# A change to a kernel

A Trainium2 kernel in raw Bass. Each change is traced through the code before it is run; then its result is given, and at the end why.

## The inputs

From the reference program:

~~~python
kernel_name = 'mk_seq_postln_d1_jaxref_r4_720aa2'
~~~

The reference program's inputs, by name, type and shape:

~~~text
L0_attn_x: float32 [8, 512, 256]
L0_attn_Wqkv: float32 [768, 256]
L0_attn_bqkv: float32 [768]
L0_attn_Wout: float32 [256, 256]
L0_attn_bout: float32 [256]
L0_attn_Wimp: float32 [1, 256]
L0_attn_bimp: float32 [1]
L0_attn_Walpha: float32 [16, 256]
L0_attn_balpha: float32 [16]
L0_attn_spike_threshold: float32 []
L0_attn_log_k: float32 [16]
L0_attn_qk_scale: float32 []
L0_ffn_ln1_g: float32 [256]
L0_ffn_ln1_b: float32 [256]
L0_ffn_ln2_g: float32 [256]
L0_ffn_ln2_b: float32 [256]
L0_ffn_Wq: float32 [256, 256]
L0_ffn_Wk: float32 [256, 256]
L0_ffn_Wv: float32 [256, 256]
L0_ffn_Wo: float32 [256, 256]
L0_ffn_Wg: float32 [256, 8]
L0_ffn_W1: float32 [8, 256, 1024]
L0_ffn_b1: float32 [8, 1024]
L0_ffn_W2: float32 [8, 1024, 256]
L0_ffn_b2: float32 [8, 256]
~~~

## The kernel

This version passes the check below. Parts that the changes do not touch are left out, as marked.

~~~python
from contextlib import ExitStack
from math import factorial, log
import concourse.bass as bass
from concourse import mybir
ALU = mybir.AluOpType
ACT = mybir.ActivationFunctionType
AX = mybir.AxisListType
F32 = mybir.dt.float32
F16 = mybir.dt.float16
BF16 = mybir.dt.bfloat16
P = 128
EPS = 1e-5
# ... lines 13 to 20 left out
def build(nc, a, out):
    x_d = a["L0_attn_x"]
    B, T, C = x_d.shape
    H = a["L0_attn_log_k"].shape[0]
    D = C // H
    E, _, F = a["L0_ffn_W1"].shape
    NT = T // P
    N = B * NT
    CH = C // P
    FC = F // P
    HPC = H // CH
    G = 4
    NG = H // G
# ... lines 34 to 36 left out
    WCOL = QKW + VAI
    W = [P * (i + 1) for i in range(NT)]
    OFF = {3: 0, 2: 512, 0: 896, 1: 1024}
    SW = sum(W)
    REGIONS = [[3], [2, 0], [1]]
# ... lines 42 to 51 stand in the diff
        def sb(ctx, name, shape, dt=F32):
            return ctx.enter_context(nc.sbuf_tensor(name, shape, dt))
        X = sb(top, "X", [P, N, C])
        ident = sb(top, "ident", [P, P])
        identb = sb(top, "identb", [P, P], BF16)
        epsc = sb(top, "epsc", [P, 1])
        mis = top.enter_context(nc.psum_tensor("misc", [P, 512], F32))
        setup_pool = sem("setup_pool")
        passed = sem("passed")
        with ExitStack() as ctx:
            SUB = 4
            GROUPS = B * NG
            HEADS = B * H
# ... lines 65 to 70 left out
            POS = {0: (0, 0), 1: (512, 0), 3: (896, 384), 2: (1024, 0)}
            WT = sb(ctx, "WT", [P, CH, WCOL])
            WOT = sb(ctx, "WOT", [P, CH, C])
            mask = sb(ctx, "mask", [P, P], BF16)
            identh = sb(ctx, "identh", [P, P], F16)
            shiftc = sb(ctx, "shiftc", [P, P], F16)
            bias = sb(ctx, "bias", [P, WCOL])
# ... lines 78 to 82 left out
            XR = sb(ctx, "XRa", [P, NT, C])
# ... lines 84 to 98 left out
            VS = sb(ctx, "VSa", [P, 2, NT, H, 32])
# ... lines 100 to 105 left out
            Y = sb(ctx, "Y", [P, 2, NT, C])
# ... lines 107 to 113 left out
            SeP = [ctx.enter_context(nc.psum_tensor(f"SeP{i}", [P, 512], F32)) for i in range(2)]
            tP = [ctx.enter_context(nc.psum_tensor(f"tPa{i}", [P, 512], F32)) for i in range(2)]
            avP = ctx.enter_context(nc.psum_tensor("avP", [P, 512], F32))
            planes_d = nc.dram_tensor("planes_a_scratch", [2, 2, 4 * CH, P, T], F16, kind="Internal").ap()
            WL = PT[:, :, :].rearrange("p g w -> p (g w)")
            WQR = WL[:, 0:6 * C].rearrange("p (r c) -> p r c", r=6)
            WOR = WL[:, 6 * C:8 * C].rearrange("p (r c) -> p r c", r=2)
# ... lines 121 to 193 left out
                    def chain(ins):
                        step[0] += 1
                        ins.then_inc(dve_a0, 1)
                        dve.wait_ge(dve_a0, step[0])
# ... lines 198 to 243 left out
            se_full = sem("se_full")
            comb_ready = sem("comb_ready")
# ... lines 246 to 289 left out
            with nc.Block() as block:
# ... lines 291 to 387 left out
                def _(act):
                    act.preload_act_table_set("natural_log_exp_and_others")
                    for n in range(BEGIN, END):
# ... lines 391 to 401 left out
                        if t < 3 and 0 <= h < HEADS:
# ... lines 403 to 405 left out
                            at, w = [(0, 512), (512, 512), (1024, 256)][t]
# ... lines 407 to 409 left out
                        if 0 <= h < HEADS:
# ... lines 411 to 415 left out
                            act.activation(w, w, ACT.Square, bias=gsc[:, b % 2, 1, i, hh:hh + 1],
                                           scale=gsc[:, b % 2, 0, i, hh:hh + 1]).then_inc(hyp_ready, 1)
# ... lines 418 to 436 left out
                        if b is not None:
                            act.wait_ge(pb_out, nth["a", 0, b] + 1)
                            act.activation(AI[:, 1, :, :], AI[:, 0, :, :], ACT.Exp, scale=-1.0).then_inc(ea_ready, 1)
# ... lines 440 to 445 left out
                        if b is not None:
                            act.wait_ge(var_ready, b + 1)
                            act.activation(sd[:, 0, :], mv[:, :, 1], ACT.Sqrt, bias=epsc[:, :]).then_inc(sd_ready, 1)
# ... lines 449 to 452 left out
                def _(pe):
                    def op(h, o, lo, hi):
                        j = h % G
                        depth = R3 + 1 if o >= 2 else R3
                        return STG[64 * (j % 2):64 * (j % 2) + depth, (h // G) % STGS, o, j // 2, lo:hi]
# ... lines 458 to 462 left out
                    def output_rows(i, b, r):
                        for k in range(CH):
                            mm = pe.matmul(mis[:, r * C:(r + 1) * C], YT[:, k, (2 * i + r) * P:(2 * i + r + 1) * P],
                                           WOT[:, k, :], start=(k == 0), stop=(k == CH - 1))
# ... lines 467 to 472 stand in the diff
                                pe.wait_ge(staged[(s // G) % STGS], 320 * (s // G // STGS + 1))
                            if rc >= 2:
                                pe.wait_ge(ln_ready, rc - 1)
                            at = 0
                            for i in REGIONS[t]:
                                mm = pe.matmul(mP[rc % 2][:, at:at + W[i]], op(s, 2, i * P, (i + 1) * P), op(s, 3, 0, W[i]),
# ... lines 479 to 482 left out
                        if t < 3 and 0 <= h < HEADS:
# ... lines 484 to 489 left out
                            for k in ([0], [1, 3], [2])[t]:
                                at = POS[k][1]
                                for i in range(k, NT):
                                    pe.matmul(tP[xc % 2][:, at + (i - k) * P:at + (i - k + 1) * P],
                                              YZ[:, h % NYZ, OFF[i] + k * P:OFF[i] + (k + 1) * P], ident[:, :],
                                              is_transpose=True, start=first, stop=False)
                                    first = False
                            for k in ([0], [1, 3], [2])[t]:
                                at = POS[k][1]
                                mm = pe.matmul(tP[xc % 2][:, at:at + T - k * P], shiftc[:, :],
# ... lines 500 to 514 stand in the diff
                                continue
                            b = g // NG
# ... lines 517 to 522 left out
                            for j in range(G):
                                at = POS[k][0]
# ... lines 525 to 578 left out
                def _(dve):
                    step = [0]
                    def chain(ins):
                        step[0] += 1
                        ins.then_inc(dve_a, 1)
                        dve.wait_ge(dve_a, step[0])
# ... lines 585 to 723 left out
        with ExitStack() as ctx:
# ... lines 725 to 748 left out
            Y = sb(ctx, "Yb", [P, 2, NT, C])
# ... lines 750 to 759 left out
            planes_d = nc.dram_tensor("planes_scratch", [2, 2, 2 * CH, P, T], F16, kind="Internal").ap()
# ... lines 761 to 763 left out
            bank = [mis, ctx.enter_context(nc.psum_tensor("bankb", [P, 512], F32))]
            b_loaded = sem("b_loaded")
            b_set = sem("b_set")
            zeroed = sem("zeroed")
# ... lines 768 to 820 left out
            with nc.Block() as block:
                @block.sync
                def _(sp):
# ... lines 824 to 833 left out
                    for n in range(BEGIN, END):
# ... lines 835 to 853 left out
                        for half in range(2):
                            b = at_batch(n, -5, 2 + 8 * half)
                            if b is not None:
# ... lines 857 to 860 left out
                                par = half
                                for jj, planes in [(0, (0, 0)), (1, (0, 1)), (2, (1, 0))]:
                                    for qk in range(2):
                                        src = planes_d[b % 2, planes[qk], 2 * qk:2 * qk + 2].rearrange("c (hh r d) t -> r d (c hh) t", r=2, d=D)
# ... lines 865 to 871 stand in the diff
                            sp.dma_start(x2_d[b], RS[:, :, :]).then_inc(stored_x, 16)
                    sp.wait_ge(stored_x, 16 * B)
                    sp.wait_ge(zeroed, 16)
                @block.gpsimd
                def _(pool):
                    pool.memset(VS[:, :, :, :, :].rearrange("p s i h d -> p (s i h) d")[:, :, D:32], 0.0).then_inc(b_set, 1)
                    pool.memset(Z[:, :], 0.0).then_inc(b_set, 1)
# ... lines 879 to 883 left out
                    for n in range(BEGIN, END):
# ... lines 885 to 892 left out
                        for u in range(2 * CH):
                            b = at_batch(n, -8 + u // 2, 4 + 3 * (u % 2))
                            if b is not None:
# ... lines 896 to 900 left out
                                pool.tensor_tensor(LO[:, u, :], QF[:, u, :], HI[:, u, :], ALU.subtract).then_inc(blo, 1)
# ... lines 902 to 982 left out
                    def turned(dst, rows, k):
                        for i in range(NT):
                            mm = pe.transpose(dst[:, i * P:(i + 1) * P], rows(i)[:, k * P:(k + 1) * P], ident[:, :])
                        return mm
# ... lines 987 to 1081 left out
                def _(dve):
                    steps = [0]
                    def chain(ins):
                        steps[0] += 1
                        ins.then_inc(dve_b, 1)
                        dve.wait_ge(dve_b, steps[0])
# ... lines 1088 to 1095 left out
                    for n in range(BEGIN, END):
# ... lines 1097 to 1114 left out
                        if g is not None:
                            dve.wait_ge(yr_full, g + 1)
                            b, at = g // NG, G * (g % NG) * D
# ... lines 1118 to 1121 left out
                            dve.tensor_tensor(Y[:, b % 2, :, at:at + G * D].rearrange("p i (j d) -> p i j d", d=D), av[:, :, :, 0:D],
                                              rin[:, :, :].unsqueeze(3).broadcast_to([P, NT, G, D]), ALU.mult).then_inc(by_ready, 1)
                        for i in range(NT):
                            b = at_batch(n, -15, 2 * i)
                            if b is not None:
                                ins = stats(0, X[:, NT * b + i, :], i)
                                if i == NT - 1:
                                    ins.then_inc(var1, 1)
# ... lines 1130 to 1135 left out
                        for i in range(NT):
                            b = at_batch(n, 20 + i // 2, 4 * (i % 2) + (3 if i < 2 else 2))
                            if b is not None:
                                dve.wait_ge(x2_ready, 2 * b + i // RT + 1)
                                ins = stats(1, X2[:, i, :], i)
                                if i == NT - 1:
                                    ins.then_inc(var2, 1)
                        b = at_batch(n, 22, 2)
                        if b is not None:
                            dve.wait_ge(sd2, b + 1)
                            if b >= 1:
# ... lines 1147 to 1196 stand in the diff
            sel_ready = sem("sel_ready")
            rank_full = sem("rank_full")
            parts_ready = sem("parts_ready")
            idx_ready = sem("idx_ready")
# ... lines 1201 to 1211 stand in the diff
            gathered = [sem(f"gathered{i}") for i in range(RG)]
            xb_loaded = [sem(f"xb_loaded{i}") for i in range(RG)]
            z_ready = sem("z_ready")
            var3 = sem("var3")
            sd3 = sem("sd3")
# ... lines 1217 to 1251 stand in the diff
                        sp.dma_start(XB[:, n % RG, :], x2_d[n // NT, :, n % NT, :]).then_inc(xb_loaded[n % RG], 16)
                        if n >= 2:
                            sp.wait_ge(o_ready, n - 1)
                            sp.dma_start(out_t[(n - 2) // NT, :, (n - 2) % NT, :], ZO[:, n % 2, :]).then_inc(o_stored[n % 2], 16)
                    for n in range(N - 2, N):
                        sp.wait_ge(o_ready, n + 1)
                        sp.dma_start(out_t[n // NT, :, n % NT, :], ZO[:, n % 2, :]).then_inc(o_stored[n % 2], 16)
                    for s in range(2):
                        sp.wait_ge(o_stored[s], 16 * N // 2)
                @block.gpsimd
# ... lines 1262 to 1274 stand in the diff
                            pool.indirect_dma_start(out=xs_d.rearrange("s p c -> (s p) c"),
# ... lines 1276 to 1282 stand in the diff
                        for k, dst in enumerate((Y1, Y2)):
                            pool.indirect_dma_start(out=dst[:, n % RG, :], out_offset=None,
                                                    in_=ys_d.rearrange("s p c -> (s p) c"),
                                                    in_offset=bass.IndirectOffsetOnAxis(ap=idx[:, k, n:n + 1], axis=0)).then_inc(gathered[n % RG], 16)
                @block.scalar
# ... lines 1288 to 1389 stand in the diff
                    def chain(ins):
                        step[0] += 1
# ... lines 1392 to 1416 stand in the diff
                    chain(dve.tensor_reduce(vec[1], tmp[1], AX.X, ALU.add))
                    chain(dve.reciprocal(vec[2], vec[1]))
                    chain(dve.tensor_tensor(tmp[2], tmp[1], over_e(vec[2]), ALU.mult))
                    def prefix(src, bufs, n, at):
                        d, turn = 1, 0
                        while d < n:
                            dst = bufs[turn]
                            chain(dve.tensor_copy(at(dst, 0, d), at(src, 0, d)))
                            chain(dve.tensor_tensor(at(dst, d, n), at(src, d, n), at(src, 0, n - d), ALU.add))
                            src, turn, d = dst, 1 - turn, 2 * d
# ... lines 1427 to 1438 left out
                    dve.sem_inc(sel_ready, 1)
# ... lines 1440 to 1443 left out
                    dve.wait_ge(rank_full, 1)
                    dve.wait_ge(cst, 7)
                    tot = tmp[0]
# ... lines 1447 to 1460 stand in the diff
                        chain(dve.tensor_reduce(vec[5], tmp[3], AX.X, ALU.add))
                        chain(dve.tensor_copy(idx[:, k, :], vec[5]))
                    chain(dve.tensor_tensor(cmp_s, tilen[:, :].unsqueeze(2).broadcast_to([P, SLOTS, E]),
                                            ev[4].unsqueeze(1).broadcast_to([P, SLOTS, E]), ALU.is_ge))
                    count = HT[:, 1, E * SLOTS:E * SLOTS + SLOTS]
# ... lines 1466 to 1485 stand in the diff
                        dve.wait_ge(xb_loaded[n % RG], 16 * (n // RG + 1))
                        chain(dve.scalar_tensor_tensor(XB[:, n % RG, :], z, gate[:, 0, n:n + 1], XB[:, n % RG, :], ALU.mult, ALU.add))
                        if n >= 2:
                            dve.wait_ge(o_stored[n % 2], 16 * (n // 2))
                        chain(dve.scalar_tensor_tensor(ZO[:, n % 2, :], Y2[:, n % RG, :], gate[:, 1, n:n + 1], XB[:, n % RG, :],
                                                       ALU.mult, ALU.add))
                        dve.sem_inc(z_ready, 1)
# ... lines 1493 to 1497 left out
                        dve.tensor_scalar(ZO[:, n % 2, :], ZO[:, n % 2, :], mv[:, n % 2, 0:1], sd[:, n % 2, 1:2],
                                          ALU.subtract, ALU.mult).then_inc(o_ready, 1)
# ... lines 1500 to 1515 left out
~~~

## The check

Each version is built for the chip and then run in the instruction-level simulator with its race detector on. The run must end, and the outputs must be finite and agree with the reference within bounds. A version can fail by a data race, a semaphore race, a deadlock, NaN or inf, wrong values, a read of memory that it has not written, or a refusal by the build. The simulator fills memory that was never written with NaN and refuses most reads of bytes that still belong to an earlier tile. The race detector takes semaphore waits and drains, with what follows from them, as order. Queue order serves between TensorE's matmuls and transposes, except in the row-tile case below; on another engine it does not order a compute instruction's write after an earlier compute instruction's read, whatever the distance. It also counts as data races, when nothing orders them, two engines on one PSUM bank and 32-partition quadrant, reads included; two matmuls from different row tiles of one tiling mode into one bank and quadrant; and two Pool instructions in which different Q7 cores both read or both write the same 16 partitions, the cores being counted from each operand's start partition. A wait on an engine's compute instruction covers its earlier compute instructions. Most reads of SBUF or PSUM bytes last written under another tensor's name are refused, padding included.

## Change 1, to the kernel above

~~~diff
--- before.py
+++ after.py
@@ -42,10 +42,11 @@
     assert D == 16 and NT == 4 and T == 512 and H == 16 and C == 256 and SW == 1280
     x_t = x_d.rearrange("b (t p) c -> b p t c", p=P)
     out_t = out.rearrange("b (t p) c -> b p t c", p=P)
-    SLOTS = 2 * N + E
+    ROWS = 2 * P
+    SLOTS = N + E - 1
     x2_d = nc.dram_tensor("x2_scratch", [B, P, NT, C], F32, kind="Internal").ap()
-    xs_d = nc.dram_tensor("rows_scratch", [SLOTS, P, C], F32, kind="Internal").ap()
-    ys_d = nc.dram_tensor("results_scratch", [SLOTS, P, C], F32, kind="Internal").ap()
+    xs_d = nc.dram_tensor("rows_scratch", [2 * SLOTS, P, C], F32, kind="Internal").ap()
+    ys_d = nc.dram_tensor("results_scratch", [2 * SLOTS, P, C], F32, kind="Internal").ap()
     with ExitStack() as top:
         def sem(name):
             return top.enter_context(nc.semaphore(name))
@@ -467,6 +468,15 @@
                         return mm
                     for n in range(BEGIN, END):
                         s, t = n // SUB, n % SUB
+                        h = s - 3
+                        if 0 <= h < HEADS:
+                            i = NT - 1 - t
+                            tc = NT * h + t
+                            if tc >= 2:
+                                pe.wait_ge(comb_ready, tc - 1)
+                            pe.matmul(SeP[tc % 2][:, 0:W[i]], op(h, 0, i * P, (i + 1) * P), op(h, 1, 0, W[i]), start=True, stop=False)
+                            mm = pe.matmul(SeP[tc % 2][:, i * P:W[i]], identb[:, :], mask[:, :], start=False, stop=True)
+                            mm.then_inc(se_full, 1)
                         if t < 3 and 0 <= s < HEADS:
                             rc = 3 * s + t
                             if t == 0 and s % G == 0:
@@ -500,15 +510,6 @@
                                                DG[:, h % 2, k:NT, :].rearrange("p i q -> p (i q)"), start=False,
                                                stop=(k == (0, 3, 2)[t]))
                             mm.then_inc(tp_full, 1)
-                        h = s - 3
-                        if 0 <= h < HEADS:
-                            i = NT - 1 - t
-                            tc = NT * h + t
-                            if tc >= 2:
-                                pe.wait_ge(comb_ready, tc - 1)
-                            pe.matmul(SeP[tc % 2][:, 0:W[i]], op(h, 0, i * P, (i + 1) * P), op(h, 1, 0, W[i]), start=True, stop=False)
-                            mm = pe.matmul(SeP[tc % 2][:, i * P:W[i]], identb[:, :], mask[:, :], start=False, stop=True)
-                            mm.then_inc(se_full, 1)
                         for k in range(NT):
                             g = at_group(n, SUB * 9 + k)
                             if g is None:
@@ -865,7 +866,7 @@
                                         dst = 64 * par + D * jj
                                         sp.dma_start(STG[dst:dst + D, b % 2, qk, :, :], src[par]).then_inc(staged[b % 2], 16)
                                 if b == 0 and half == 1:
-                                    sp.dma_start(xs_d.rearrange("s p c -> p s c"), Z[:, :].unsqueeze(1).broadcast_to([P, SLOTS, C])).then_inc(zeroed, 16)
+                                    sp.dma_start(xs_d.rearrange("s p c -> p s c"), Z[:, :].unsqueeze(1).broadcast_to([P, 2 * SLOTS, C])).then_inc(zeroed, 16)
                         b = at_batch(n, 21, 6)
                         if b is not None:
                             sp.wait_ge(rs_ready, 2 * b + 2)
@@ -1147,50 +1148,65 @@
                                 dve.wait_ge(xn2, NT * b)
                             scales(1).then_inc(nr2, 1)
         with ExitStack() as ctx:
-            W1S = sb(ctx, "W1S", [P, E, CH, F])
-            W2S = sb(ctx, "W2S", [P, E, FC, C])
-            w1_loaded = sem("w1_loaded")
-            HS = sb(ctx, "HS", [P, 2, F])
-            HT = sb(ctx, "HT", [P, 2, F])
-            B1S = sb(ctx, "B1S", [3, E * F], BF16)
+            SCALE = 128.0
+            STGW = 4
+            CHUNKS = 2 * E
+            PER_E = CH * F
+            W1H = sb(ctx, "W1H", [P, E * PER_E], F16)
+            W1L = sb(ctx, "W1L", [P, E * PER_E], F16)
+            W2H = sb(ctx, "W2H", [P, E * PER_E], F16)
+            with ExitStack() as early:
+                HS = sb(early, "HS", [P, 2, F])
+                HT = sb(early, "HT", [P, 2, F])
+            W2L = sb(ctx, "W2L", [P, E * PER_E], F16)
+            B1T = sb(ctx, "B1T", [P, E * FC])
             B2S = sb(ctx, "B2S", [3, E * C], BF16)
             tri = sb(ctx, "tri", [P, P], BF16)
             ones = sb(ctx, "ones", [P, P], BF16)
             selb = sb(ctx, "selb", [P, N * E], BF16)
-            keys = sb(ctx, "keys", [P, N])
+            KEYS = N // 2
+            keys = sb(ctx, "keys", [P, KEYS])
             tilen = sb(ctx, "tilen", [P, SLOTS])
-            intsc = sb(ctx, "intsc", [P, N + SLOTS], mybir.dt.int32)
+            intsc = sb(ctx, "intsc", [P, KEYS + SLOTS], mybir.dt.int32)
             idx = sb(ctx, "idx", [P, 2, N], mybir.dt.uint32)
             expert = sb(ctx, "expert", [P, SLOTS], mybir.dt.int32)
             gate = sb(ctx, "gate", [P, 2, N])
             bst = sb(ctx, "bstc", [P, 6])
             mv = sb(ctx, "mvc", [P, 2, 2])
             sd = sb(ctx, "sdc", [P, 2, 2])
-            hP = [ctx.enter_context(nc.psum_tensor(f"hP{i}", [P, F], F32)) for i in range(2)]
-            hTP = ctx.enter_context(nc.psum_tensor("hTP", [P, F], F32))
-            yP = ctx.enter_context(nc.psum_tensor("yP", [P, 512], F32))
+            XH = sb(ctx, "XH", [P, 2, CH, ROWS], F16)
+            XLO = sb(ctx, "XLO", [P, 2, CH, ROWS], F16)
+            b2f = sb(ctx, "b2f", [P, 2, 16])
+            bp = sb(ctx, "bp", [P, 3, 16], BF16)
+            b1f = sb(ctx, "b1f", [E * FC, P])
+            with ExitStack() as early:
+                STW = sb(early, "STW", [P, STGW, PER_E])
+            H32 = sb(ctx, "H32", [P, 4, 2, ROWS])
+            HH = sb(ctx, "HH", [P, 2, FC, ROWS], F16)
+            HL = sb(ctx, "HL", [P, 2, FC, ROWS], F16)
+            hP = [ctx.enter_context(nc.psum_tensor(f"hP{i}", [P, 512], F32)) for i in range(4)]
+            yP = [ctx.enter_context(nc.psum_tensor(f"yP{i}", [P, 512], F32)) for i in range(2)]
             tmp = [HS[:, n // 4, (n % 4) * 256:(n % 4) * 256 + N * E].rearrange("p (n e) -> p n e", e=E) for n in range(8)]
-            cmp_e = HT[:, 0, 0:E * N].rearrange("p (e n) -> p e n", e=E)
+            cmp_e = HT[:, 0, 0:E * KEYS].rearrange("p (e n) -> p e n", e=E)
             cmp_s = HT[:, 1, 0:SLOTS * E].rearrange("p (s e) -> p s e", e=E)
             vec = [HT[:, 0, 512 + N * n:512 + N * n + N] for n in range(6)]
             ev = [HT[:, 0, 768 + E * n:768 + E * n + E] for n in range(6)]
-            b32 = HT[:, 0, 832:832 + 80]
-            bp = sb(ctx, "bp", [P, 3, 80], BF16)
-            if N * C >= 20 * C:
-                XR = X
-            else:
-                XR = sb(ctx, "XR", [P, 20, C])
-            XS = XR[:, 0:2, :]
-            XT = XR[:, 2:4, :].rearrange("p s (k t) -> p s k t", k=CH)
-            YS = XR[:, 4:6, :]
+            XS = X[:, 0:4, :].rearrange("p (s h) c -> p s h c", s=2)
+            YS = X[:, 4:8, :].rearrange("p (s h) c -> p s h c", s=2)
             RG = 4
-            Y1 = XR[:, 6:6 + RG, :]
-            Y2 = XR[:, 10:10 + RG, :]
-            XB = XR[:, 14:14 + RG, :]
-            ZO = XR[:, 18:20, :]
-            w2_loaded = sem("w2_loaded")
-            cb_loaded = sem("cb_loaded")
-            cb_moved = sem("cb_moved")
+            Y1 = X[:, 8:8 + RG, :]
+            Y2 = X[:, 12:12 + RG, :]
+            XB = X[:, 16:16 + RG, :]
+            ZO = X[:, 20:22, :]
+            XT = X[:, 24:26, :]
+            w_loaded = [sem(f"w_loaded{i}") for i in range(STGW)]
+            w_hi = sem("w_hi")
+            w_lo = sem("w_lo")
+            b1_loaded = sem("b1_loaded")
+            b1_turned = sem("b1_turned")
+            b1_ready = sem("b1_ready")
+            b2_loaded = sem("b2_loaded")
+            b2_moved = sem("b2_moved")
             cst = sem("cst")
             lg_off = sem("lg_off")
             lg_exp = sem("lg_exp")
@@ -1201,11 +1217,11 @@
             scattered = sem("scattered")
             xs_loaded = [sem(f"xs_loaded{i}") for i in range(2)]
             xt_full = sem("xt_full")
-            xt_ready = sem("xt_ready")
+            xt_out = sem("xt_out")
+            xh_ready = sem("xh_ready")
             h_full = sem("h_full")
-            h_ready2 = sem("h_ready2")
-            ht_full = sem("ht_full")
-            ht_ready = sem("ht_ready")
+            h_out = sem("h_out")
+            hl_ready = sem("hl_ready")
             y_full = sem("y_full")
             ys_ready = sem("ys_ready")
             ys_stored = [sem(f"ys_stored{i}") for i in range(2)]
@@ -1217,35 +1233,52 @@
             o_ready = sem("o_ready")
             o_stored = [sem(f"o_stored{i}") for i in range(2)]
             dve_c = sem("dve_c")
-            HALF = SLOTS // 2
+            LOOPS = (SLOTS - 3) // 2
+            assert SLOTS == 2 * LOOPS + 3
+            def planes(c):
+                hi, lo = (W1H, W1L) if c < E else (W2H, W2L)
+                e = c % E
+                return hi[:, e * PER_E:(e + 1) * PER_E], lo[:, e * PER_E:(e + 1) * PER_E]
             with nc.Block() as block:
                 @block.sync
                 def _(sp):
-                    sp.dma_start(b32[:, 0:64], a["L0_ffn_b1"].rearrange("e f -> (e f)").rearrange("(p j) -> p j", p=P)).then_inc(cb_loaded, 16)
-                    sp.dma_start(b32[:, 64:80], a["L0_ffn_b2"].rearrange("e f -> (e f)").rearrange("(p j) -> p j", p=P)).then_inc(cb_loaded, 16)
-                    for e in range(E):
-                        sp.dma_start(W1S[:, e, :, :], a["L0_ffn_W1"][e].rearrange("(k p) f -> p k f", p=P)).then_inc(w1_loaded, 16)
-                    for e in range(E):
-                        sp.dma_start(W2S[:, e, :, :], a["L0_ffn_W2"][e].rearrange("(k p) c -> p k c", p=P)).then_inc(w2_loaded, 16)
+                    sp.dma_start(b1f[:, :], a["L0_ffn_b1"].rearrange("e (k p) -> (e k) p", p=P)).then_inc(b1_loaded, 16)
+                    sp.dma_start(b2f[:, 0, :], a["L0_ffn_b2"].rearrange("e f -> (e f)").rearrange("(p j) -> p j", p=P)).then_inc(b2_loaded, 16)
+                    def load_w(c):
+                        if c >= STGW:
+                            sp.wait_ge(w_lo, c - STGW + 1)
+                        e = c % E
+                        if c < E:
+                            src = a["L0_ffn_W1"][e].rearrange("(k p) f -> p k f", p=P)
+                            dst = STW[:, c % STGW, :].rearrange("p (k f) -> p k f", f=F)
+                        else:
+                            src = a["L0_ffn_W2"][e].rearrange("(k p) c -> p k c", p=P)
+                            dst = STW[:, c % STGW, :].rearrange("p (k c) -> p k c", c=C)
+                        sp.dma_start(dst, src).then_inc(w_loaded[c % STGW], 16)
+                    for c in range(STGW):
+                        load_w(c)
                     sp.wait_ge(parts_ready, 3)
                     for r in range(3):
-                        sp.dma_start(B1S[r:r + 1, :], bp[:, r, 0:64]).then_inc(cb_moved, 16)
-                        sp.dma_start(B2S[r:r + 1, :], bp[:, r, 64:80]).then_inc(cb_moved, 16)
+                        sp.dma_start(B2S[r:r + 1, :], bp[:, r, :]).then_inc(b2_moved, 16)
+                    for c in range(STGW, CHUNKS):
+                        load_w(c)
                     sp.wait_ge(scattered, 16 * 2 * N)
-                    def load(q, s):
-                        sp.wait_ge(xt_full, 2 * q + (s + 1))
-                        sp.dma_start(XS[:, s, :], xs_d[bass.ds(2 * q + s, 1)].rearrange("a p c -> (a p) c")).then_inc(xs_loaded[s], 16)
-                    def store(q, s):
-                        sp.wait_ge(ys_ready, 2 * q + (s + 2))
-                        sp.dma_start(ys_d[bass.ds(2 * q + s, 1)].rearrange("a p c -> (a p) c"), YS[:, s, :]).then_inc(ys_stored[s], 16)
-                    load(0, 0)
-                    load(0, 1)
-                    with sp.Fori(0, HALF - 1) as q:
+                    def load(at, s, turned):
+                        sp.wait_ge(xt_full, turned)
+                        sp.dma_start(XS[:, s, :, :], xs_d[bass.ds(at, 2)].rearrange("h p c -> p h c")).then_inc(xs_loaded[s], 16)
+                    def store(at, s, done):
+                        sp.wait_ge(ys_ready, done)
+                        sp.dma_start(ys_d[bass.ds(at, 2)].rearrange("h p c -> p h c"), YS[:, s, :, :]).then_inc(ys_stored[s], 16)
+                    load(0, 0, 1)
+                    load(2, 1, 2)
+                    with sp.Fori(0, LOOPS) as q:
                         for s in range(2):
-                            load(q + 1, s)
-                            store(q, s)
-                    store(HALF - 1, 0)
-                    store(HALF - 1, 1)
+                            load(4 * q + (2 * s + 4), s, 2 * q + (s + 3))
+                            store(4 * q + 2 * s, s, 2 * q + (s + 3))
+                    last = 2 * LOOPS
+                    load(2 * (last + 2), 0, last + 3)
+                    for j in range(last, SLOTS):
+                        store(2 * j, j % 2, j + 3)
                     for n in range(N):
                         if n >= RG:
                             sp.wait_ge(z_ready, n - RG + 1)
@@ -1262,13 +1295,13 @@
                 def _(pool):
                     pool.memset(tri[:, :], 1.0).then_inc(cst, 1)
                     pool.memset(ones[:, :], 1.0).then_inc(cst, 1)
-                    pool.iota(intsc[:, 0:N], pattern=[[P, N]], base=0, channel_multiplier=0).then_inc(cst, 1)
-                    pool.iota(intsc[:, N:N + SLOTS], pattern=[[1, SLOTS]], base=0, channel_multiplier=0).then_inc(cst, 1)
+                    pool.iota(intsc[:, 0:KEYS], pattern=[[ROWS, KEYS]], base=0, channel_multiplier=0).then_inc(cst, 1)
+                    pool.iota(intsc[:, KEYS:KEYS + SLOTS], pattern=[[1, SLOTS]], base=0, channel_multiplier=0).then_inc(cst, 1)
                     pool.wait_ge(cst, 4)
                     pool.affine_select(out=tri[:, :], in_=tri[:, :], compare_op=ALU.is_gt, fill=0.0,
                                        base=0, pattern=[[1, P]], channel_multiplier=-1).then_inc(cst, 1)
-                    pool.tensor_copy(keys[:, :], intsc[:, 0:N]).then_inc(cst, 1)
-                    pool.tensor_copy(tilen[:, :], intsc[:, N:N + SLOTS]).then_inc(cst, 1)
+                    pool.tensor_copy(keys[:, :], intsc[:, 0:KEYS]).then_inc(cst, 1)
+                    pool.tensor_copy(tilen[:, :], intsc[:, KEYS:KEYS + SLOTS]).then_inc(cst, 1)
                     pool.wait_ge(idx_ready, 1)
                     for n in range(N):
                         for k in range(2):
@@ -1276,7 +1309,7 @@
                                                     out_offset=bass.IndirectOffsetOnAxis(ap=idx[:, k, n:n + 1], axis=0),
                                                     in_=X[:, n, :], in_offset=None).then_inc(scattered, 16)
                     for s in range(2):
-                        pool.wait_ge(ys_stored[s], 16 + 16 * HALF)
+                        pool.wait_ge(ys_stored[s], 16 + 16 * ((SLOTS + 1 - s) // 2))
                     for n in range(N):
                         if n >= RG:
                             pool.wait_ge(z_ready, n - RG + 1)
@@ -1288,102 +1321,109 @@
                 def _(act):
                     act.wait_ge(lg_off, 1)
                     act.activation(tmp[1], tmp[0], ACT.Exp).then_inc(lg_exp, 1)
-                    def body(q, s):
-                        j1 = 2 * q + (s + 1)
-                        act.wait_ge(xt_full, j1 + 2)
+                    for c in range(CHUNKS):
+                        act.wait_ge(w_loaded[c % STGW], 16 * (c // STGW + 1))
+                        act.activation(planes(c)[0], STW[:, c % STGW, :], ACT.Copy, scale=SCALE).then_inc(w_hi, 1)
+                    def turned(s, full, free):
+                        act.wait_ge(xt_full, full)
+                        act.wait_ge(xh_ready, free)
                         for k in range(CH):
-                            ins = act.activation(XT[:, s, k, :], mis[:, k * P:(k + 1) * P], ACT.Identity,
+                            ins = act.activation(XT[:, k, :], mis[:, k * ROWS:(k + 1) * ROWS], ACT.Identity,
                                                  scale=gcol[:, 2, k:k + 1], bias=gcol[:, 3, k:k + 1])
-                        ins.then_inc(xt_ready, 1)
-                    def gelu(q, s):
-                        j1 = 2 * q + (s + 1)
-                        act.wait_ge(h_full, j1)
-                        act.wait_ge(ht_full, 2 * j1)
-                        act.activation(HS[:, s, :], hP[s][:, :], ACT.Gelu_apprx_tanh).then_inc(h_ready2, 1)
-                    body(0, 0)
-                    with act.Fori(0, HALF - 1) as q:
-                        body(q, 1)
-                        gelu(q, 0)
-                        body(q + 1, 0)
-                        gelu(q, 1)
-                    body(HALF - 1, 1)
-                    gelu(HALF - 1, 0)
-                    gelu(HALF - 1, 1)
+                        ins.then_inc(xt_out, 1)
+                    def gelu(e, full, free):
+                        for f in range(FC):
+                            b = f // 2
+                            if f % 2 == 0:
+                                act.wait_ge(h_full, full + b)
+                                act.wait_ge(hl_ready, free + b)
+                            ins = act.activation(H32[:, b, f % 2, :], hP[b][:, (f % 2) * ROWS:(f % 2 + 1) * ROWS], ACT.Gelu_apprx_tanh,
+                                                 bias=B1T[:, bass.ds(e * FC + f, 1)], scale=1.0 / SCALE)
+                            if f % 2 == 1:
+                                ins.then_inc(h_out, 1)
+                    def expert_of(j):
+                        return act.value_load(expert[0:1, bass.ds(j, 1)], min_val=0, max_val=E - 1)
+                    act.wait_ge(idx_ready, 1)
+                    act.wait_ge(b1_ready, 1)
+                    turned(0, 3, 1)
+                    turned(1, 4, 2)
+                    gelu(expert_of(0), 9, 1)
+                    with act.Fori(0, LOOPS) as q:
+                        for s in range(2):
+                            gelu(expert_of(2 * q + (s + 1)), 8 * q + (4 * s + 13), 8 * q + (4 * s + 5))
+                            turned(s, 2 * q + (s + 5), 2 * q + (s + 3))
+                    last = 2 * LOOPS
+                    gelu(expert_of(last + 1), 4 * last + 13, 4 * last + 5)
+                    turned(0, last + 5, last + 3)
+                    gelu(expert_of(last + 2), 4 * last + 17, 4 * last + 9)
                     for n in range(N):
                         act.wait_ge(var3, n + 1)
                         act.activation(sd[:, n % 2, 0:1], mv[:, n % 2, 1:2], ACT.Sqrt, bias=epsc[:, :]).then_inc(sd3, 1)
                 @block.tensor
                 def _(pe):
                     pe.wait_ge(cst, 7)
+                    pe.wait_ge(b1_loaded, 16)
+                    pe.transpose(mis[:, 0:E * FC], b1f[:, :], ident[0:E * FC, 0:E * FC]).then_inc(b1_turned, 1)
                     pe.wait_ge(sel_ready, 1)
                     pe.matmul(hP[0][:, 0:N * E], tri[:, :], selb[:, :], start=True, stop=True)
                     pe.matmul(hP[1][:, 0:N * E], ones[:, :], selb[:, :], start=True, stop=True).then_inc(rank_full, 1)
                     pe.wait_ge(idx_ready, 1)
-                    pe.wait_ge(cb_moved, 96)
-                    pe.wait_ge(w1_loaded, 16 * E)
-                    pe.wait_ge(w2_loaded, 16 * E)
-                    w1f = W1S[:, :, :, :].rearrange("p e k f -> p (e k f)")
-                    w2f = W2S[:, :, :, :].rearrange("p e k c -> p (e k c)")
-                    def turn_x(q, s):
-                        j1 = 2 * q + (s + 1)
-                        pe.wait_ge(xs_loaded[s], 16 * q + 16)
-                        pe.wait_ge(xt_ready, j1)
+                    pe.wait_ge(b2_moved, 48)
+                    pe.wait_ge(b1_ready, 1)
+                    pe.wait_ge(w_lo, CHUNKS)
+                    def turn(s, loads, free):
+                        pe.wait_ge(xs_loaded[s], loads)
+                        pe.wait_ge(xh_ready, free)
                         for k in range(CH):
-                            mm = pe.transpose(mis[:, k * P:(k + 1) * P], XS[:, s, k * P:(k + 1) * P], ident[:, :])
+                            for h in range(2):
+                                mm = pe.transpose(mis[:, k * ROWS + h * P:k * ROWS + (h + 1) * P], XS[:, s, h, k * P:(k + 1) * P], ident[:, :])
                         mm.then_inc(xt_full, 1)
-                    def hidden(q, s, half, e):
-                        j1 = 2 * q + (s + 1)
-                        if half == 0:
-                            pe.wait_ge(xt_ready, j1 + 1)
-                            pe.wait_ge(h_ready2, j1)
-                        dst = hP[s][:, half * 512:(half + 1) * 512]
-                        for k in range(CH):
-                            pe.matmul(dst, XT[:, s, k, :], w1f[:, bass.ds(e * (CH * F) + (k * F + half * 512), 512)],
-                                      start=(k == 0), stop=False)
-                        mm = pe.matmul(dst, ones[0:3, :], B1S[:, bass.ds(e * F + half * 512, 512)], start=False, stop=True)
-                        if half == 1:
-                            mm.then_inc(h_full, 1)
-                    def turn_h(q, s):
-                        j1 = 2 * q + (s + 1)
-                        pe.wait_ge(h_ready2, j1 + 2)
-                        for half in range(2):
-                            pe.wait_ge(ht_ready, 2 * j1 + (half - 1))
-                            for k in range(FC // 2 * half, FC // 2 * (half + 1)):
-                                mm = pe.transpose(hTP[:, k * P:(k + 1) * P], HS[:, s, k * P:(k + 1) * P], ident[:, :])
-                            mm.then_inc(ht_full, 1)
-                    def outputs(q, s, e):
-                        j1 = 2 * q + (s + 1)
-                        pe.wait_ge(ys_ready, j1)
+                    def hidden(s, e, ready, free):
+                        pe.wait_ge(xh_ready, ready)
+                        for f in range(FC):
+                            b = f // 2
+                            if f % 2 == 0 and free is not None:
+                                pe.wait_ge(h_out, free + b)
+                            dst = hP[b][:, (f % 2) * ROWS:(f % 2 + 1) * ROWS]
+                            for k in range(CH):
+                                hi = W1H[:, bass.ds(e * PER_E + (k * F + f * P), P)]
+                                lo = W1L[:, bass.ds(e * PER_E + (k * F + f * P), P)]
+                                pe.matmul(dst, hi, XH[:, s, k, :], start=(k == 0), stop=False)
+                                pe.matmul(dst, hi, XLO[:, s, k, :], start=False, stop=False)
+                                mm = pe.matmul(dst, lo, XH[:, s, k, :], start=False, stop=(k == CH - 1))
+                            if f % 2 == 1:
+                                mm.then_inc(h_full, 1)
+                    def outputs(s, e, ready, free):
+                        pe.wait_ge(ys_ready, free)
+                        pe.matmul(yP[s][:, :], ones[0:3, :], B2S[:, bass.ds(e * C, C)].unsqueeze(1).broadcast_to([3, 2, C]),
+                                  start=True, stop=False)
                         for k in range(FC):
-                            if k % (FC // 2) == 0:
-                                pe.wait_ge(ht_ready, 2 * j1 + (1 + k // (FC // 2)))
-                            pe.matmul(yP[:, 0:C], HT[:, s, k * P:(k + 1) * P], w2f[:, bass.ds(e * (FC * C) + k * C, C)],
-                                      start=(k == 0), stop=False)
-                        pe.matmul(yP[:, 0:C], ones[0:3, :], B2S[:, bass.ds(e * C, C)], start=False, stop=True).then_inc(y_full, 1)
+                            if k % 2 == 0:
+                                pe.wait_ge(hl_ready, ready + k // 2)
+                            hi = W2H[:, bass.ds(e * PER_E + k * C, C)]
+                            lo = W2L[:, bass.ds(e * PER_E + k * C, C)]
+                            for w, src in ((hi, HH), (hi, HL), (lo, HH)):
+                                for h in range(2):
+                                    mm = pe.matmul(yP[s][:, h * C:(h + 1) * C], src[:, s, k, h * P:(h + 1) * P], w,
+                                                   start=False, stop=(k == FC - 1 and w is lo and h == 1))
+                        mm.then_inc(y_full, 1)
                     def expert_of(j):
                         return pe.value_load(expert[0:1, bass.ds(j, 1)], min_val=0, max_val=E - 1)
-                    def step(q, s, pq, ps):
-                        e = expert_of(2 * q + s)
-                        hidden(q, s, 0, e)
-                        if pq is not None:
-                            turn_h(pq, ps)
-                        hidden(q, s, 1, e)
-                        return e
-                    turn_x(0, 0)
-                    step(0, 0, None, None)
-                    turn_x(0, 1)
-                    with pe.Fori(0, HALF - 1) as q:
-                        step(q, 1, q, 0)
-                        turn_x(q + 1, 0)
-                        outputs(q, 0, expert_of(2 * q))
-                        step(q + 1, 0, q, 1)
-                        turn_x(q + 1, 1)
-                        outputs(q, 1, expert_of(2 * q + 1))
-                    last = HALF - 1
-                    step(last, 1, last, 0)
-                    outputs(last, 0, expert_of(2 * last))
-                    turn_h(last, 1)
-                    outputs(last, 1, expert_of(2 * last + 1))
+                    turn(0, 16, 1)
+                    turn(1, 16, 2)
+                    hidden(0, expert_of(0), 2, None)
+                    with pe.Fori(0, LOOPS) as q:
+                        for s in range(2):
+                            hidden(1 - s, expert_of(2 * q + (s + 1)), 2 * q + (s + 3), 8 * q + (4 * s + 1))
+                            turn(s, 16 * q + 32, 2 * q + (s + 3))
+                            outputs(s, expert_of(2 * q + s), 8 * q + (4 * s + 5), 2 * q + (s + 1))
+                    last = 2 * LOOPS
+                    hidden(1, expert_of(last + 1), last + 3, 4 * last + 1)
+                    turn(0, 16 * LOOPS + 32, last + 3)
+                    outputs(0, expert_of(last), 4 * last + 5, last + 1)
+                    hidden(0, expert_of(last + 2), last + 4, 4 * last + 5)
+                    outputs(1, expert_of(last + 1), 4 * last + 9, last + 2)
+                    outputs(0, expert_of(last + 2), 4 * last + 13, last + 3)
                 @block.vector
                 def _(dve):
                     step = [0]
@@ -1392,25 +1432,28 @@
                         ins.then_inc(dve_c, 1)
                         dve.wait_ge(dve_c, step[0])
                     dve.sem_inc(xt_full, 2)
-                    dve.sem_inc(xt_ready, 1)
-                    dve.sem_inc(h_ready2, 2)
-                    dve.sem_inc(ht_full, 4)
-                    dve.sem_inc(ht_ready, 2)
-                    dve.sem_inc(ys_ready, 1)
+                    dve.sem_inc(xh_ready, 1)
+                    dve.sem_inc(h_full, 8)
+                    dve.sem_inc(hl_ready, 4)
+                    dve.sem_inc(y_full, 2)
+                    dve.sem_inc(ys_ready, 2)
                     dve.sem_inc(ys_stored[0], 16)
                     dve.sem_inc(ys_stored[1], 16)
                     def over_e(v):
                         return v.unsqueeze(2).broadcast_to([P, N, E])
-                    dve.wait_ge(cb_loaded, 32)
-                    rest = HT[:, 0, 912:992]
-                    chain(dve.tensor_copy(bp[:, 0, :], b32))
+                    dve.wait_ge(b2_loaded, 16)
+                    rest = b2f[:, 1, :]
+                    chain(dve.tensor_scalar(b2f[:, 0, :], b2f[:, 0, :], SCALE, None, ALU.mult))
+                    chain(dve.tensor_copy(bp[:, 0, :], b2f[:, 0, :]))
                     dve.sem_inc(parts_ready, 1)
-                    chain(dve.tensor_tensor(rest, b32, bp[:, 0, :], ALU.subtract))
+                    chain(dve.tensor_tensor(rest, b2f[:, 0, :], bp[:, 0, :], ALU.subtract))
                     chain(dve.tensor_copy(bp[:, 1, :], rest))
                     dve.sem_inc(parts_ready, 1)
                     chain(dve.tensor_tensor(rest, rest, bp[:, 1, :], ALU.subtract))
                     chain(dve.tensor_copy(bp[:, 2, :], rest))
                     dve.sem_inc(parts_ready, 1)
+                    dve.wait_ge(b1_turned, 1)
+                    dve.tensor_copy(B1T[:, :], mis[:, 0:E * FC]).then_inc(b1_ready, 1)
                     chain(dve.tensor_reduce(vec[0], LG[:, :, :], AX.X, ALU.max))
                     dve.tensor_tensor(tmp[0], LG[:, :, :], over_e(vec[0]), ALU.subtract).then_inc(lg_off, 1)
                     dve.wait_ge(lg_exp, 1)
@@ -1447,14 +1490,14 @@
                     chain(dve.tensor_copy(tot, hP[1][:, 0:N * E].rearrange("p (n e) -> p n e", e=E)))
                     inc = prefix(tot, [tmp[1], tmp[2]], N, lambda v, lo, hi: v[:, lo:hi, :])
                     chain(dve.tensor_copy(ev[0], inc[:, N - 1, :]))
-                    chain(dve.tensor_tensor(cmp_e, ev[0].unsqueeze(2).broadcast_to([P, E, N]),
-                                            keys[:, :].unsqueeze(1).broadcast_to([P, E, N]), ALU.is_gt))
+                    chain(dve.tensor_tensor(cmp_e, ev[0].unsqueeze(2).broadcast_to([P, E, KEYS]),
+                                            keys[:, :].unsqueeze(1).broadcast_to([P, E, KEYS]), ALU.is_gt))
                     chain(dve.tensor_reduce(ev[1], cmp_e, AX.X, ALU.add))
                     tinc = prefix(ev[1], [ev[2], ev[3]], E, lambda v, lo, hi: v[:, lo:hi])
                     chain(dve.tensor_tensor(ev[4], tinc, ev[1], ALU.subtract))
                     chain(dve.tensor_tensor(tmp[3], inc, tot, ALU.subtract))
                     chain(dve.tensor_tensor(tmp[4], hP[0][:, 0:N * E].rearrange("p (n e) -> p n e", e=E), tmp[3], ALU.add))
-                    chain(dve.scalar_tensor_tensor(tmp[7], ev[4].unsqueeze(1).broadcast_to([P, N, E]), float(P), tmp[4],
+                    chain(dve.scalar_tensor_tensor(tmp[7], ev[4].unsqueeze(1).broadcast_to([P, N, E]), float(ROWS), tmp[4],
                                                    ALU.mult, ALU.add))
                     for k in range(2):
                         chain(dve.tensor_tensor(tmp[3], first[k], tmp[7], ALU.mult))
@@ -1466,20 +1509,45 @@
                     chain(dve.tensor_reduce(count, cmp_s, AX.X, ALU.add))
                     chain(dve.tensor_scalar(expert[:, :], count, -1.0, None, ALU.add))
                     dve.sem_inc(idx_ready, 1)
-                    def copies(q, s):
-                        j1 = 2 * q + (s + 1)
-                        for half in range(2):
-                            dve.wait_ge(ht_full, 2 * j1 + (3 + half))
-                            dve.tensor_copy(HT[:, s, half * 512:(half + 1) * 512], hTP[:, half * 512:(half + 1) * 512]).then_inc(ht_ready, 1)
-                    def result(q, s):
-                        j1 = 2 * q + (s + 1)
-                        dve.wait_ge(y_full, j1)
-                        dve.wait_ge(ys_stored[s], 16 * q + 16)
-                        dve.tensor_copy(YS[:, s, :], yP[:, 0:C]).then_inc(ys_ready, 1)
-                    with dve.Fori(0, HALF) as q:
+                    for c in range(CHUNKS):
+                        hi, lo = planes(c)
+                        dve.wait_ge(w_hi, c + 1)
+                        dve.scalar_tensor_tensor(lo, STW[:, c % STGW, :], SCALE, hi, ALU.mult, ALU.subtract).then_inc(w_lo, 1)
+                    mid = sem("dve_mid")
+                    dve.sem_inc(mid, 1)
+                    def split_x(s, out, done, order):
+                        dve.wait_ge(xt_out, out)
+                        dve.wait_ge(h_full, done)
+                        dve.tensor_copy(XH[:, s, :, :], XT[:, :, :]).then_inc(mid, 1)
+                        dve.wait_ge(mid, order)
+                        dve.tensor_tensor(XLO[:, s, :, :], XT[:, :, :], XH[:, s, :, :], ALU.subtract).then_inc(xh_ready, 1)
+                    def split_h(s, out, done, order):
+                        dve.wait_ge(y_full, done)
+                        for b in range(4):
+                            dve.wait_ge(h_out, out + b)
+                            dve.tensor_copy(HH[:, s, 2 * b:2 * b + 2, :], H32[:, b, :, :]).then_inc(mid, 1)
+                            dve.wait_ge(mid, order + b)
+                            dve.tensor_tensor(HL[:, s, 2 * b:2 * b + 2, :], H32[:, b, :, :], HH[:, s, 2 * b:2 * b + 2, :],
+                                              ALU.subtract).then_inc(hl_ready, 1)
+                    def result(s, full, stored):
+                        dve.wait_ge(y_full, full)
+                        dve.wait_ge(ys_stored[s], stored)
+                        dve.tensor_scalar(YS[:, s, :, :].rearrange("p h c -> p (h c)"), yP[s][:, :], 1.0 / SCALE, None, ALU.mult).then_inc(ys_ready, 1)
+                    split_x(0, 1, 4, 2)
+                    split_x(1, 2, 8, 3)
+                    split_h(0, 1, 1, 4)
+                    with dve.Fori(0, LOOPS) as q:
                         for s in range(2):
-                            copies(q, s)
-                            result(q, s)
+                            split_h(1 - s, 8 * q + (4 * s + 5), 2 * q + (s + 2), 10 * q + (5 * s + 8))
+                            split_x(s, 2 * q + (s + 3), 8 * q + (4 * s + 12), 10 * q + (5 * s + 12))
+                            result(s, 2 * q + (s + 3), 16 * q + 16)
+                    last = 2 * LOOPS
+                    split_h(1, 4 * last + 5, last + 2, 5 * last + 8)
+                    split_x(0, last + 3, 4 * last + 12, 5 * last + 12)
+                    result(0, last + 3, 16 * LOOPS + 16)
+                    split_h(0, 4 * last + 9, last + 3, 5 * last + 13)
+                    result(1, last + 4, 16 * LOOPS + 16)
+                    result(0, last + 5, 16 * LOOPS + 32)
                     for n in range(N):
                         z = Y1[:, n % RG, :]
                         dve.wait_ge(gathered[n % RG], 32 * (n // RG + 1))
~~~

### Trace

1. The diff in order.
 - `SLOTS = N + E - 1`, `ROWS = 2 * P`. `xs_d` and `ys_d` hold `2 * SLOTS` blocks.
 - The PE score block (`SeP`, `comb_ready`, `se_full`) moves to the head of its iteration.
 - The zeroing DMA covers `2 * SLOTS` blocks.
 - Weights become fp16 planes W1H, W1L, W2H, W2L. HS/HT share bytes with W2L, and STW shares bytes with H32/HH/HL.
 - PSUM becomes mis, four hP and two yP.
 - Semaphores are renamed. SP, Pool, ACT, PE and DVE loops are rewritten for 256-row tiles.

2. Sizes. `b32[:, 0:64]` held E*F, so E*F = 8192. The removed 16 columns for E*C with C = 256 give E = 8, hence F = 1024, FC = 8, CH = 2. Index `X[:, 24:26]` and `tmp` width 256 agree with N = 32. SLOTS = 39 and LOOPS = 18, so 2*18+3 = 39 and the assert holds.

3. Are 39 tiles enough? There are 8192 assignments. The sum of ceil(c/256) over 8 experts is at most (8192+8*255)/256, floored to 39. One expert receives at most 4096 if the two choices differ. KEYS = 16 with thresholds 0 to 3840 counts 16 tiles, so `cmp_e` suffices. The largest row index is below 39*256 = 9984 = 78*128. `cmp_s` uses columns 0–311 of HT row 1 and count 312–350; vec and ev keep their places.

4. Space, in bytes per partition. Four planes take 131072, X 32768 and STW 32768 (H32+HH+HL need 24576 under it), in all 196608. ident, identb and epsc take 772. B1T takes 256, B2S 4096, tri/ones/selb 1024, keys/tilen/intsc 440, idx/expert/gate 668, bst/mv/sd 56, XH/XLO 4096, b2f/bp 224 and b1f 512. Together that is 208752; LG at [P,32,8] adds 1024. Against about 212992, roughly 3 KiB remains for gcol, padding and unseen top-level tensors. The full total cannot be formed, so some doubt remains. PSUM has 1+4+2 = 7 banks, plainly inside 8.

5. HS/HT against W2L. Does W2L destroy routing data? DVE writes W2L only for c >= 8, after `dve.sem_inc(idx_ready, 1)`. Every routing read of HS/HT on DVE is followed by its `chain` wait, except that of the subtraction that raises lg_off; that one and ACT's use of tmp are covered by `dve.wait_ge(lg_exp, 1)`. All of W2L is written by eight chunks of 2048 before PE passes `pe.wait_ge(w_lo, CHUNKS)`.

6. STW against H32/HH/HL. The first H32 write follows `act.wait_ge(h_full, 9)`, reachable only by PE after w_lo = 16, and each w_lo follows w_hi. So all STW reads are complete. HH and HL follow h_out. SP refills slot c%4 after w_lo >= c-3, which is chunk c-4. w_loaded has one load in flight per slot.

7. Is the weight phase live? DVE reaches its weight loop only after routing, which needs lg_exp; ACT supplies that before its copies. SP's `parts_ready` wait is met before routing. PE's B1 transpose needs cst and b1_loaded, independent of DVE. B1T is copied out of mis before `turn(0,...)`, through b1_ready.

8. xt_full starts at 2, xh_ready at 1. For tile j, load waits xt_full j+1: values 1, 2, then 2q+s+3. The last, j = 38, waits 39, so tile 36 has been turned. turn j waits xh_ready j+1, so mis has been read for tile j-1. xs_loaded at j = 38 is 320, its twentieth load. ACT waits xt_full j+3 and xh_ready j+1 before overwriting XT. split_x waits xt_out j+1 and h_full 4j+4 (4, 8, 12, …, 156), so XH[s] is free of tile j-2.

9. h_full starts at 8, hl_ready at 4. gelu j waits 4j+9+b and 4j+1+b. First trip: 9 and 1. q = 5, s = 1, j = 12: 57 and 49. Last, j = 38: 161 and 153. hidden j waits xh_ready j+2 and h_out 4(j-1)+1+b, so its bank has been read. split_h waits y_full j+1 and h_out 4j+1+b. `mid` starts at 1: orders are 2, 3, 4–7, then 8–11 and 12 per trip. The tail orders 188, 192 and 193 also agree.

10. y_full and ys_ready start at 2. outputs j waits hl_ready 4j+5+k//2 and ys_ready j+1. result j waits y_full j+3 and the previous store: 16q+16, with 304, 304 and 320 at the tail. Stores wait j+3. Pool finally waits 16+16*20 and 16+16*19, which are the actual store counts.

11. Deadlock across engines? PE order is hidden j+1, turn j+2, outputs j; DVE order is split_h j+1, split_x j+2, result j; ACT order is gelu j+1, turned j+2. split_h j+1 needs outputs j-1 only. turn j+2 needs a load, behind store j-1, which follows result j-1. Every edge points to earlier work. DVE's initial increments precede the PE increments because PE first waits xh_ready, which DVE raises after the xt_full and split work.

12. Arithmetic. Planes hold 128W split into hi and lo; three products are kept. GELU uses `scale=1.0 / SCALE` with B1T[p, e*8+k] = b1[e, 128k+p], matching f on partitions. B2 is scaled by 128 and result divides it. In hP, an odd f with `start=(k == 0)` clears the bank's written bits. The Trainium skill's PSUM page says only bits are cleared, and the even f group is already finished, so its data stays. In yP the bias matmul starts the full bank and everything else accumulates.

13. Operand legality. fp16 pairs with fp16, bf16 with bf16, and outputs are fp32. The bias matmul's moving pattern is [3,2,256] with a zero step into 512 contiguous columns: 512 elements on each side. DVE takes one PSUM input at most, and SBUF pairs start at partition 0. Dynamic slices as stationary weights and as ACT bias are new; nothing printed forbids them.

14. X reuse. XS is loaded after `scattered`; YS, XT, XB and ZO follow from that through xs_loaded or later SP order. Zeroing is waited on in the earlier block.

15. The moved score block. op(h) for h = s-3 was staged at its own group's start, three heads before. comb_ready tc-1 concerns tc-2, two iterations back. A consumer that used se_full to cover later transposes of the same iteration would lose cover, yet the consumers stand in left-out lines. Each visible product, tp_full and se_full, still has its own increment.

16. No fault follows from the printed lines. What remains doubtful is the SBUF margin, unseen waits around se_full, and the new dynamic operands. The riskiest new access is H32/HH/HL over STW; `pe.wait_ge(w_lo, CHUNKS)` closes it. The forecast is a pass.

Verdict before the run: it passes the check (chance of passing: 74 in 100).

### Result

The version passed the check. It also gave the right result on a Trainium2 chip.

## Why change 1 passed

A near version was refused by the build:

~~~text
AssertionError: ran out of SBUF while allocating tensor HS (dt.float32[128, 2, 1024]); need 8192B, have 2944B (base=226400, top=229344)
  line 1581, in kernel: build(nc, args, out)
  line 1181, in build: HS = sb(early, "HS", [P, 2, F])
  line 54, in sb: return ctx.enter_context(nc.sbuf_tensor(name, shape, dt))
~~~

From that version to this one:

~~~diff
--- before.py
+++ after.py
@@ -1156,4 +1156,7 @@
             W1L = sb(ctx, "W1L", [P, E * PER_E], F16)
             W2H = sb(ctx, "W2H", [P, E * PER_E], F16)
+            with ExitStack() as early:
+                HS = sb(early, "HS", [P, 2, F])
+                HT = sb(early, "HT", [P, 2, F])
             W2L = sb(ctx, "W2L", [P, E * PER_E], F16)
             B1T = sb(ctx, "B1T", [P, E * FC])
@@ -1179,6 +1182,4 @@
             with ExitStack() as early:
                 STW = sb(early, "STW", [P, STGW, PER_E])
-                HS = sb(early, "HS", [P, 2, F])
-                HT = sb(early, "HT", [P, 2, F])
             H32 = sb(ctx, "H32", [P, 4, 2, ROWS])
             HH = sb(ctx, "HH", [P, 2, FC, ROWS], F16)
~~~

The tightest place is SBUF. The rule is the allocator's, shown by the message: all simultaneously open tensors must end no higher than `top=229344`. In the near version HS stood behind `STW = sb(early, "STW", [P, STGW, PER_E])`, at base 226400; 2944 bytes were left. HS and HT take 8192 each, 16384 together, so they were 13440 short.

This version opens them in a separate `early` stack that closes just before `W2L = sb(ctx, "W2L", [P, E * PER_E], F16)`. W2L takes 16384 x 2 = 32768 bytes and covers their 16384, so they cost nothing. STW's end then stays at 226400 (derived, as nothing else moved). H32, HH and HL take 8192 each, 24576 in all, inside STW's closed 32768.

Sharing is safe only by order. DVE writes W2L for c >= 8, after its chained routing and `dve.sem_inc(idx_ready, 1)`; ACT's read of `tmp[0]` ends before `dve.wait_ge(lg_exp, 1)` passes. `pe.wait_ge(w_lo, CHUNKS)` keeps H32, HH and HL off STW until all 16 chunks are split. The version without these orders was not run.

The trace in hindsight. Steps 4 to 6 decided it: the space sum and both overlays. Step 4's listed sum, 208752, recounts correctly. Step 11 is false in saying xh_ready is one "which DVE raises after the xt_full and split work": `dve.sem_inc(xh_ready, 1)` comes before any split and alone meets the `xh_ready` wait of `turn(0, 16, 1)`; `pe.wait_ge(idx_ready, 1)` orders the initial increments. Step 15's "three heads before" is three only for h % 4 = 0; the `staged` wait at the group's start lies up to six heads earlier. Step 9's "First trip: 9 and 1" is false: those are the waits of `gelu(expert_of(0), 9, 1)` before the loop, and the loop's first trip begins with 13 and 5; its `mid` orders 8–11 and 12 likewise belong to one half of that trip, the other half having 13–16 and 17. Step 15 rested on left-out consumers. The result settles the SBUF doubt (2944 bytes free at the peak of this last scope), the build's acceptance of the dynamic operands and, for the checker, the unseen `se_full` waits.

To carry over. When a change overlays tensors by closing an allocation scope early, add up the peak at each nested allocation, then find the wait that puts the last access of the old tensor before the first write of the new one.
